# A change to a kernel

A Trainium2 kernel in raw Bass. Each change is traced through the code before it is run; then its result is given, and at the end why.

## The inputs

The reference program's inputs, by name, type and shape:

~~~text
L0_attn_x: float32 [32, 256, 128]
L0_attn_Wqkv: float32 [128, 384]
L0_attn_bqkv: float32 [384]
L0_attn_W1p: float32 [128, 64]
L0_attn_W2p: float32 [128, 64]
L0_attn_plucker_scale: float32 [16]
L0_attn_Wout: float32 [128, 128]
L0_attn_bout: float32 [128]
L0_ffn_weight_q: int8 [128, 128]
L0_ffn_weight_scale: float32 [128]
L0_ffn_bias: float32 [128]
L1_attn_Wc_down: float32 [128, 64]
L1_attn_Wq_up: float32 [64, 128]
L1_attn_Wkv_up: float32 [64, 16]
L1_attn_Wc_proj: float32 [128, 128]
L1_ffn_wqkv: float32 [2, 128, 1536]
L1_ffn_q_scale: float32 [2, 64]
L1_ffn_k_scale: float32 [2, 64]
L1_ffn_wo: float32 [2, 512, 128]
L1_ffn_ln_g: float32 [2, 128]
L1_ffn_ln_b: float32 [2, 128]
L1_ffn_w1: float32 [2, 128, 682]
L1_ffn_b1: float32 [2, 682]
L1_ffn_w2: float32 [2, 341, 128]
L1_ffn_b2: float32 [2, 128]
~~~

## The kernel

This version passes the check below. Parts that the changes do not touch are left out, as marked.

~~~python
from contextlib import ExitStack
import concourse.bass as bass
from concourse import mybir
P = 128
T = 256
NT = T // P
D = 128
H = 16
DH = D // H
R = 4
G = H // R
W = P // R
QC = 64
NC = T // QC
DEPTH = 4
QDEPTH = 6
LAG = 2
SEGS = 4
LATEST = 8
ONE = DH + 6
HW = DH + 1
NL = 6
HL = H * NL
WH = 8
WD = 64
INNER = WH * WD
WIN = 64
NW = T // WIN
HP = WH // 2
HID = 341
HCH = [(0, 128), (128, 128), (256, HID - 256)]
LN_EPS = 1e-5
Q_EPS = 1e-6
LINE_EPS2 = 1e-24
ROUND = 12582912.0
ALU = mybir.AluOpType
ACT = mybir.ActivationFunctionType
AX = mybir.AxisListType.X
# ... lines 39 to 41 left out
def build(nc, ins, out, NB, phases=("A", "B", "C0", "D0", "C1", "D1"), debug=None):
    ctx = ExitStack()
    with ctx:
        def sb(name, shape, dt=F32):
            return ctx.enter_context(nc.sbuf_tensor(name, shape, dt))
        NCONST = 19
        NSETUP = 7
        SECOND = NB + 1
# ... lines 50 to 56 left out
        def S(name):
            name = goes_on.get(name, (name,))[0]
            if name not in sems:
                sems[name] = ctx.enter_context(nc.semaphore(name))
            return sems[name]
        def at(name, count):
            return count + goes_on.get(name, (name, 0))[1] * NB
        def seen(count):
            return not isinstance(count, int) or count > 0
        def carry(eng):
            eng.sem_inc(S("carried"), 1)
        def scratch(name):
            return nc.dram_tensor(name, (NB * T, D), F32, kind="Internal").ap()
# ... lines 70 to 72 left out
        def tile_of(dram, b):
            return dram[bass.ds(b * T, T), :].rearrange("(t p) d -> p t d", p=P)
        nat = ctx.enter_context(nc.psum_tensor("nat", [P, 4, 512], F32))
        t_ps = ctx.enter_context(nc.psum_tensor("t_ps", [P, 2, 512], F32))
        bank6, bank7 = (ctx.enter_context(nc.psum_tensor(f"bank{k}", [P, 512], F32)) for k in (6, 7))
        bank4, bank5 = t_ps[:, 0], t_ps[:, 1]
        query_ps, key_ps = nat, t_ps
        ident = sb("ident", [P, P])
        ident_bf = sb("ident_bf", [P, P], BF16)
        tri_T = sb("tri_T", [P, W])
        tri = sb("tri", [P, 2, 2, QC], BF16)
        one_row = sb("one_row", [P, 1])
        neg_half = sb("neg_half", [P, 64])
# ... lines 86 to 132 left out
        lrn = sb("lrn", [P, NT * H])
        qT = sb("qT", [P, QDEPTH, G, T])
        kT = sb("kT", [P, QDEPTH, G, T])
        v_blk = sb("v_blk", [P, QDEPTH, NC, R, 2, W])
        negmax = sb("negmax", [P, R, 2, NC])
        negmax_T = sb("negmax_T", [P, W])
        pT = sb("pT", [P, 2, 2 * R * QC * (1 + 2 + 3 + 4)])
        part = sb("part", [P, 2 * T])
        inv = sb("inv", [P, NT * 2 * R, 2])
# ... lines 142 to 171 left out
        on = sb("on", [P, NT, INNER])
# ... lines 173 to 190 left out
        def bc(ap, n):
            return ap.unsqueeze(len(ap.shape)).broadcast_to(list(ap.shape) + [n])
        def pipeline(eng, step):
            def on(i):
                return tuple(0 <= i + s < NB for s in (1, 0, -1, -2))
            for i in range(-1, NB + 2):
                step(i, i % 2, on(i))
        def causal_pipeline(eng, parts):
            for g in range(-1, SECOND + NB + LATEST):
                for seg in range(SEGS):
                    for layer, part in enumerate(parts):
                        i = g - SECOND * layer
                        if i >= -1:
                            part(i, seg, lambda s: 0 <= i - s < NB,
                                 lambda s: -LAG * layer <= i - s < NB - LAG * (1 - layer))
        def key_chunk(jc):
            return T - QC * jc, 2 * R * (T * jc - QC * jc * (jc - 1) // 2)
        def query_unit(u):
            return NC - 1 - u // 2, u % 2
        def key_unit(u):
            return NC - 1 - query_unit(u)[0], 1 - u % 2
        def layer_of(n):
            return n // NB
        QUERY_AHEAD, KEY_AHEAD = 1, 0
        def query_bank(r):
            return query_ps[:, r]
        def key_bank(r):
            return key_ps[:, r % 2]
        def sp_causal(sp, layer):
            base = layer * NB
            def load(i, n, m):
                if layer == 1:
                    sp.wait_ge(S("stored"), 16 * (i + 1))
                    carry(sp)
                if seen(n - 3):
                    sp.wait_ge(S("xn"), n - 3)
                    carry(sp)
                if seen(n):
                    sp.wait_ge(S("xl"), 16 * n)
                    carry(sp)
                sp.dma_start(xt[:, m], tile_of(x_in if layer == 0 else x1_d, i)).then_inc(S("xl"), 16)
            def load_again(i, n, m):
                if seen(n - 3):
                    sp.wait_ge(S("res_a" if layer == 0 else "added"), n - 3)
                    carry(sp)
                if seen(n):
                    sp.wait_ge(S("xr"), 16 * n)
                    carry(sp)
                sp.dma_start(xr[:, m], tile_of(x_in if layer == 0 else x1_d, i)).then_inc(S("xr"), 16)
            def maxima_in(n, m):
                sp.wait_ge(S("ntr"), n + 1)
                carry(sp)
                for j in range(2):
                    for half in range(2):
                        rows = QC * j + W * half
                        to = qT[ONE:P:W, n % QDEPTH, 2 * j:2 * j + 2].rearrange("p k (c h w) -> p (k c) h w", c=NC, h=2)
                        sp.dma_start(to[:, :, half], negmax_T[rows:rows + W]).then_inc(S("neg"), 16)
            def xn_out(i, n, m):
                sp.wait_ge(S("xn"), n + 1)
                carry(sp)
                if seen(i):
                    sp.wait_ge(S("xn_stored"), 16 * i)
                    carry(sp)
                sp.dma_start(tile_of(xn_d, i), xn[:, m]).then_inc(S("xn_stored"), 16)
            def store(i, n, m):
                sp.wait_ge(S("added"), n + 1)
                carry(sp)
                if seen(n):
                    sp.wait_ge(S("stored"), 16 * n)
                    carry(sp)
                sp.dma_start(tile_of(x1_d if layer_of(n) == 0 else x2_d, n % NB), res[:, m]).then_inc(S("stored"), 16)
            def step(i, seg, on, late):
                def at_stage(s):
                    return i - s, base + i - s, (base + i - s) % DEPTH
                if (layer, seg) == (0, 0):
                    if on(4):
                        maxima_in(*at_stage(4)[1:])
                elif (layer, seg) == (0, 1):
                    if on(4):
                        load_again(*at_stage(4))
                elif (layer, seg) == (0, 2):
                    if on(-1):
                        load(*at_stage(-1))
                    if late(6):
                        store(*at_stage(6))
                elif (layer, seg) == (1, 0):
                    if on(5):
                        load_again(*at_stage(5))
                elif (layer, seg) == (1, 1):
                    if on(3):
                        maxima_in(*at_stage(3)[1:])
                elif (layer, seg) == (1, 2):
                    if on(-1):
                        load(*at_stage(-1))
                    if late(5):
                        store(*at_stage(5))
                elif (layer, seg) == (1, 3):
                    if on(0):
                        xn_out(*at_stage(0))
            return step
        x_in = ins["x"]
        def natural(dram, b):
            return dram[bass.ds(b * T, T), :].rearrange("(t p) d -> p t d", p=P)
        def load_shifted(sp, src, i, par, name):
            half = D // 2
            sp.dma_start(hs[:, par, :, 0:half], natural(src, i)[:, :, 0:half]).then_inc(S(name), 16)
            sp.dma_start(hs[1:P, par, 0, half:D], src[bass.ds(i * T, P - 1), half:D]).then_inc(S(name), 16)
            sp.dma_start(hs[:, par, 1, half:D], src[bass.ds(i * T + P - 1, P), half:D]).then_inc(S(name), 16)
# ... lines 299 to 369 left out
        def _(sp):
# ... lines 371 to 386 left out
            for layer in range(2):
                if f"C{layer}" not in phases:
                    continue
                if layer == 1:
# ... lines 391 to 401 left out
                sp.wait_ge(S("c_stored"), 16 * NB * (layer + 1))
                if f"D{layer}" not in phases:
                    continue
                pipeline(sp, sp_ffn(sp, layer))
# ... lines 406 to 413 left out
        def pool_causal(pool, layer):
            base = layer * NB
            tt = nc.gpsimd.tensor_tensor
            def rstd_of(n, m):
                pool.wait_ge(S("vare"), n + 1)
                tt(rstd[:], vare[:], neg_half[:, 0:NT], ALU.pow).then_inc(S("rstd"), 1)
            def line_differences(n, m):
                pool.wait_ge(S("prod"), n + 1)
                if seen(n):
                    pool.wait_ge(S("ql"), n)
                tt(lines[:], prod[:, 0], prod[:, 1], ALU.subtract).then_inc(S("lines"), 1)
            def line_squares(n, m):
                pool.wait_ge(S("lines"), n + 1)
                if seen(n):
                    pool.wait_ge(S("lss_raw"), n)
                tt(lines2[:], lines[:], lines[:], ALU.mult).then_inc(S("lines2"), 1)
            def line_norms(n, m):
                pool.wait_ge(S("lss"), n + 1)
                if seen(n):
                    pool.wait_ge(S("ql"), n)
                tt(lrn[:], lss[:], neg_half[:, 0:NT * H], ALU.pow).then_inc(S("lrn"), 1)
            def key_lines(n, m):
                pool.wait_ge(S("ql"), n + 1)
                tt(lines_of(ka, m), lines_of(qa, m, True), j_coef[:], ALU.mult).then_inc(S("kl"), 1)
            def residual_a(n, m):
                pool.wait_ge(S("xr"), 16 * (n + 1))
                if seen(n - 3):
                    pool.wait_ge(S("stored"), 16 * (n - 3))
                tt(res[:, m], xr[:, m], bias1[:], ALU.add).then_inc(S("res_a"), 1)
            def residual_b(n, m):
                pool.wait_ge(S("ffn"), n + 1)
                pool.wait_ge(S("res_a"), n + 1)
                tt(res[:, m], res[:, m], ffn[:, m], ALU.add).then_inc(S("res_out"), 1)
            def step(i, seg, on, late):
                def do(what, s, *args):
                    if on(s):
                        what(*args, base + i - s, (base + i - s) % DEPTH)
                if (layer, seg) == (0, 0):
                    do(rstd_of, 0)
                    do(residual_b, 5)
                    do(line_norms, 2)
                elif (layer, seg) == (0, 3):
                    do(key_lines, 2)
                    do(residual_a, 4)
                    do(line_differences, 1)
                    do(line_squares, 1)
                elif (layer, seg) == (1, 0):
                    do(rstd_of, 0)
            return step
        def pool_window(pool, layer):
            base = layer * NB
            tt = nc.gpsimd.tensor_tensor
            def step(i, par, on):
                if not on[1]:
                    return
                n = base + i
                def add_halves(t, a):
                    pool.wait_ge(S(f"c_rot{t}{a}"), n + 1)
                    tt(rot[:, t, a], rot[:, t, a], rot2[:, t, a], ALU.add).then_inc(S(f"c_rs{t}{a}"), 1)
# ... lines 473 to 491 left out
        def pool_ffn(pool, layer):
            base = layer * NB
            tt = nc.gpsimd.tensor_tensor
            def step(i, par, on):
                ahead, front, core, last = on
                n, nf = base + i - 1, base + i
                if core:
# ... lines 499 to 503 left out
                    else:
                        if seen(n):
                            pool.wait_ge(S("d_res"), at("d_res", n))
                        tt(hb[:], hx[:, 1 - par], b2[:], ALU.add).then_inc(S("d_hb"), 1)
                        if seen(i if not isinstance(i, int) else i):
                            pool.wait_ge(S("d_hb"), i if not isinstance(i, int) else i)
                        if seen(16 * i):
                            pool.wait_ge(S("d_x2"), 16 * i)
# ... lines 512 to 515 left out
                        pool.wait_ge(S("d_hn"), at("d_hn", nf + 1))
                    tt(drstd[:], dvare[:], neg_half[:, 0:NT], ALU.pow).then_inc(S("d_rstd"), 1)
            return step
        def lines_of(tile, m, turned=False):
            ap = tile[:, m].rearrange("p t h w -> p (t h) w")
            if not turned:
                return ap[:, :, DH:DH + NL]
            last = ap[:, :, DH + NL - 1:DH + NL]
            return bass.AP(last.tensor, last.offset, [list(last.ap[0]), [W, NT * H], [-1, NL]])
        @block.gpsimd
        def _(pool):
            nc.gpsimd.memset(neg_half[:], -0.5).then_inc(S("setup"), 1)
            nc.gpsimd.memset(v_blk[:], 0.0).then_inc(S("setup"), 1)
            nc.gpsimd.memset(qa[:], 0.0).then_inc(S("setup"), 1)
            nc.gpsimd.memset(ka[:], 0.0).then_inc(S("setup"), 1)
            pool.wait_ge(S("setup"), 4)
            for j in range(2):
                sums = v_blk[QC * j:QC * j + QC].rearrange("p m c r k w -> p (m c r k) w")
                nc.gpsimd.memset(sums[:, :, HW * j + DH:HW * j + DH + 1], 1.0).then_inc(S("setup"), 1)
                pool.wait_ge(S("setup"), 5 + j)
            nc.gpsimd.memset(ka[:].rearrange("p m t h w -> p (m t h) w")[:, :, ONE:ONE + 1], 1.0).then_inc(S("setup"), 1)
            pool.wait_ge(S("setup"), NSETUP)
            pool.wait_ge(S("consts_done"), 1)
            causal_pipeline(pool, [pool_causal(pool, layer) for layer in range(2)])
            for layer in range(2):
                if f"C{layer}" in phases:
                    if layer == 0:
                        pool.wait_ge(S("room"), 1)
                        nc.gpsimd.memset(wv[:], 1.0).then_inc(S("w_zeros"), 1)
                        nc.gpsimd.memset(hs[:], 0.0).then_inc(S("w_zeros"), 1)
                    pipeline(pool, pool_window(pool, layer))
                if f"D{layer}" in phases:
                    pipeline(pool, pool_ffn(pool, layer))
        mm = nc.tensor.matmul
        def pe_causal(pe, layer):
            base = layer * NB
            tr = nc.tensor.transpose
            def mask(tile, columns, which, r, j):
                rows = slice(QC * (r // 2), QC * (r // 2) + QC)
                mm(tile[QC * j:QC * j + QC, columns[0]:columns[1]].rearrange("p (k s) -> p k s", k=2)[:, :, columns[2]:columns[2] + QC],
                   ident_bf[rows, rows], tri[rows, which], start=True, stop=False, skip_group_check=True,
                   tile_position=(QC * (r // 2), QC * j))
            def query_scores(u, n, r, j, k):
                c, g, keys = query_unit(u)[0], 2 * j + k, QC * (query_unit(u)[0] + 1)
                return mm(query_bank(r)[QC * j:QC * j + QC, keys * k:keys * k + keys], qT[W * r:W * r + W, n % QDEPTH, g, QC * c:QC * c + QC],
                          kT[W * r:W * r + W, n % QDEPTH, g if layer == 0 else 0, 0:keys], start=False, stop=True,
                          skip_group_check=True, tile_position=(W * r, QC * j))
            def key_scores(u, n, r, j, k):
                jc, g, qs = key_unit(u)[0], 2 * j + k, key_chunk(key_unit(u)[0])[0]
                return mm(key_bank(r)[QC * j:QC * j + QC, qs * k:qs * k + qs],
                          kT[W * r:W * r + W, n % QDEPTH, g if layer_of(n) == 0 else 0, QC * jc:QC * jc + QC],
                          qT[W * r:W * r + W, n % QDEPTH, g, QC * jc:T], start=False, stop=True,
                          skip_group_check=True, tile_position=(W * r, QC * j))
            def scores(u, n, has_queries, has_keys):
                old = n - LAG
                if has_queries:
                    if u == 0:
                        pe.wait_ge(S("q_out"), 2 * n + 2)
                        pe.wait_ge(S("k_out"), 2 * n + 2)
                    if seen(8 * n + u - QUERY_AHEAD):
                        pe.wait_ge(S("max"), 8 * n + u - QUERY_AHEAD)
                if has_keys:
                    if u == 0:
                        pe.wait_ge(S("neg"), 64 * (old + 1))
                    if seen(8 * old + u - KEY_AHEAD):
                        pe.wait_ge(S("e"), 8 * old + u - KEY_AHEAD)
                (c, rp), (jc, kp) = query_unit(u), key_unit(u)
                keys, qs = QC * (c + 1), key_chunk(jc)[0]
                carry(pe)
                for r in range(2):
                    for j in range(2):
                        if has_queries:
                            mask(query_bank(2 * rp + r), (0, 2 * keys, QC * c), 0, 2 * rp + r, j)
                        if has_keys:
                            mask(key_bank(2 * kp + r), (0, 2 * qs, 0), 1, 2 * kp + r, j)
                for k in range(2):
                    for r in range(2):
                        for j in range(2):
                            if has_queries:
                                last_q = query_scores(u, n, 2 * rp + r, j, k)
                            if has_keys:
                                last_k = key_scores(u, old, 2 * kp + r, j, k)
                if has_queries:
                    last_q.then_inc(S("nat"), 1)
                if has_keys:
                    last_k.then_inc(S("t"), 1)
            def values(c, n, m):
                pe.wait_ge(S("e"), 8 * n + 2 * c + 2)
                if c == 0:
                    pe.wait_ge(S("v_out"), n + 1)
                    if seen(n):
                        pe.wait_ge(S("added"), n)
                jc = key_unit(2 * c)[0]
                qs, p0 = key_chunk(jc)
                for k in range(2):
                    for r in range(R):
                        at0 = p0 + qs * (2 * r + k)
                        last = mm(bank6[W * r:W * r + W, T * k + QC * jc:T * k + T], v_blk[:, n % QDEPTH, jc, r, k],
                                  pT[:, n % 2, at0:at0 + qs], start=(c == 0 and k == 0), stop=(c == NC - 1),
                                  skip_group_check=True, tile_position=(0, W * r))
                if c == NC - 1:
                    last.then_inc(S("pv"), 1)
            def part_T(n, m):
                pe.wait_ge(S("part"), n + 1)
                for t in range(NT):
                    for k in range(2):
                        last = tr(bank6[:, P * (2 * t + k):P * (2 * t + k) + P], part[:, T * k + P * t:T * k + P * t + P], ident[:])
                last.then_inc(S("part_T"), 1)
            def heads_out_T(n, m):
                pe.wait_ge(S("heads_out"), n + 1)
                for t in range(NT):
                    last = tr(bank6[:, P * t:P * t + P], heads_out[:, t], ident[:])
                last.then_inc(S("oT_ps"), 1)
            def project(n, m):
                pe.wait_ge(S("oT"), n + 1)
                for t in range(NT):
                    last = mm(bank6[:, D * t:D * t + D], oT[:, P * t:P * t + P],
                              (w_out if layer_of(n) == 0 else w_proj)[:], start=True, stop=True)
                last.then_inc(S("y"), 1)
            def tokens_T(n, m):
                if layer == 0:
                    pe.wait_ge(S("xq"), n + 1)
                    if seen(n - 1):
                        pe.wait_ge(S("k_out"), 2 * (n - 1))
                else:
                    pe.wait_ge(S("xn"), n + 1)
                    pe.wait_ge(S("k_out"), 2 * NB)
                    pe.wait_ge(S("q_out"), 2 * n)
                for t in range(NT):
                    last = tr(bank7[:, P * t:P * t + P], xn[:, m, t], ident[:])
# ... lines 646 to 650 left out
            def heads(n, m):
                pe.wait_ge(S("xT"), n + 1)
                for t in range(NT):
                    last = mm(bank7[:, T * t:T * t + T], xnT[:, m, P * t:P * t + P], w_qk[:], start=True, stop=True)
                last.then_inc(S("qk_ps"), 1)
            def line_points(n, m):
                pe.wait_ge(S("qk_out"), n + 1)
                for t in range(NT):
                    last = mm(bank7[:, P * t:P * t + P], xnT[:, m, P * t:P * t + P], w_p[:].rearrange("p a h c -> p (a h c)"),
                              start=True, stop=True)
                last.then_inc(S("L_ps"), 1)
            def values_of(n, m):
                pe.wait_ge(S("pl"), n + 1)
                for jc in range(NC):
                    for j in range(2):
                        mm(bank7[QC * j:QC * j + QC, QC * jc:QC * jc + QC], xnT[:, m, QC * jc:QC * jc + QC],
                           w_v[:].rearrange("p (r c) -> p r c", r=R)[:, :, 2 * DH * j:2 * DH * j + 2 * DH],
                           start=True, stop=True, skip_group_check=True, tile_position=(0, QC * j))
                for t in range(NT):
                    last = mm(bank7[:, T + D * t:T + D * t + D], xqT[:, m, P * t:P * t + P], w_int[:],
                              start=True, stop=True, skip_group_check=True)
                last.then_inc(S("v_ps"), 1)
            def heads_T(tile, jg, n, m, out):
                for g in (2 * jg, 2 * jg + 1):
                    for t in range(NT):
                        c0 = T * (g % 2) + P * t
                        last = tr(bank7[:, c0:c0 + P], tile[:, m, t, R * g:R * g + R], ident[:])
                last.then_inc(S(out), 1)
            def queries_T(jg, n, m):
                if jg == 0:
                    pe.wait_ge(S("ql"), n + 1)
                    pe.wait_ge(S("ffn"), min(n + 2, NB))
                else:
                    pe.wait_ge(S("q_out"), 2 * n + 1)
                heads_T(qa, jg, n, m, "q_ps")
            def keys_T(jg, n, m):
                if jg == 0:
                    pe.wait_ge(S("kl"), n + 1)
                    pe.wait_ge(S("q_out"), 2 * n + 2)
                else:
                    pe.wait_ge(S("k_out"), 2 * n + 1)
                heads_T(ka, jg, n, m, "k_ps")
            def latent(n, m):
                pe.wait_ge(S("xT"), n + 1)
                mm(bank7[0:64, 0:T], wc_down[:], xnT[:, m], start=True, stop=True).then_inc(S("lat_ps"), 1)
            def latent_kv_K(n, m):
                pe.wait_ge(S("lat_out"), n - base + 1)
                mm(bank7[:, 0:T], wk_up[:], latT[:, m], start=True, stop=True, skip_group_check=True)
            def latent_kv_V(n, m):
                for jc in range(NC):
                    for j in range(2):
                        last = mm(bank7[QC * j:QC * j + QC, T + QC * jc:T + QC * jc + QC], latT[:, m, QC * jc:QC * jc + QC],
                                  wv_up[:].unsqueeze(1).broadcast_to([64, 2 * R, DH]),
                                  start=True, stop=True, skip_group_check=True, tile_position=(0, QC * j))
                last.then_inc(S("v_ps"), 1)
            def latent_q(jg, n, m):
                if jg == 0:
                    pe.wait_ge(S("v_out"), n + 1)
                    pe.wait_ge(S("k_out"), 2 * n + 2)
                else:
                    pe.wait_ge(S("q_out"), 2 * n + 1)
                for g in (2 * jg, 2 * jg + 1):
                    last = mm(bank7[:, T * (g % 2):T * (g % 2) + T], wq_up[:, g], latT[:, m], start=True, stop=True,
                              skip_group_check=True)
                last.then_inc(S("q_ps"), 1)
            def step(i, seg, on, late):
                def do(what, s, *args):
                    if what is scores:
                        if on(s) or late(s + LAG):
                            scores(*args, base + i - s, on(s), late(s + LAG))
                    elif on(s):
                        what(*args, base + i - s, (base + i - s) % DEPTH)
                def do_late(what, s, *args):
                    if late(s):
                        what(*args, base + i - s, (base + i - s) % DEPTH)
                if (layer, seg) == (0, 0):
# ... lines 727 to 732 left out
                    do(scores, 3, 0)
                elif (layer, seg) == (0, 1):
                    do_late(part_T, 6)
                    do(tokens_T, 1)
                    do(scores, 3, 1)
                    do_late(heads_out_T, 6)
                    do(heads, 1)
                elif (layer, seg) == (0, 2):
                    do(scores, 3, 2)
                    do_late(project, 6)
# ... lines 743 to 745 left out
                    do_late(values, 5, 0)
                elif (layer, seg) == (0, 3):
                    do(scores, 3, 4)
                    do(queries_T, 2, 0)
                    do(scores, 3, 5)
                    do(queries_T, 2, 1)
                    do_late(values, 5, 1)
                elif (layer, seg) == (1, 0):
                    do_late(values, 5, 2)
                    do_late(values, 5, 3)
# ... lines 756 to 758 left out
                    do(scores, 2, 1)
                elif (layer, seg) == (1, 1):
                    do_late(heads_out_T, 5)
                    do(latent, 1)
                    do(scores, 2, 2)
                    do_late(project, 5)
                    do(latent_kv_K, 1)
                elif (layer, seg) == (1, 2):
                    do(scores, 2, 3)
                    do(latent_kv_V, 1)
                    do_late(values, 4, 0)
                    do(scores, 2, 4)
                    do(latent_q, 1, 0)
                elif (layer, seg) == (1, 3):
                    do(scores, 2, 5)
                    do_late(values, 4, 1)
# ... lines 775 to 777 left out
            return step
        slot_bank = [[nat[:, 2 * k + j] for j in range(2)] for k in range(2)]
        gate_bank = [slot_bank[0][0], slot_bank[0][1], slot_bank[1][0]]
        unit_ps = [nat[:, 2 * t:2 * t + 2] for t in range(NT)]
        front_bank = (bank4, bank5, bank6, bank7)
        def head_out(t):
            return unit_ps[t][:, :, 0:HP * (WD + 1)].rearrange("p r (h d) -> p r h d", h=HP)
        def pe_window(pe, layer):
            base = layer * NB
            tr = nc.tensor.transpose
            def score(t, n, par):
# ... lines 789 to 796 left out
                for r in range(2):
                    for j in range(2):
                        rows = slice(WD * r, WD * r + WD)
                        mm(ps[WIN * j:WIN * j + WIN, r], ident_bf[rows, rows], wmask_bf[rows, min(2 * t + j, 1)],
                           start=True, stop=False, skip_group_check=True, tile_position=(WD * r, WIN * j))
                for hp in range(HP):
                    for r in range(2):
                        for j in range(2):
                            w, rows = 2 * t + j, slice(WD * r, WD * r + WD)
                            k0, k1 = WIN * max(w - 1, 0), WIN * w + WIN
                            last = mm(ps[WIN * j:WIN * j + WIN, r, hp, 0:k1 - k0], wqT[rows, par, hp, WIN * w:WIN * w + WIN],
                                      wkT[rows, par, hp, k0:k1], start=False, stop=True, skip_group_check=True,
                                      tile_position=(WD * r, WIN * j))
                last.then_inc(S(f"c_score{t}"), 1)
            def probs_T(t, n):
                pe.wait_ge(S(f"c_exp{t}"), at(f"c_exp{t}", n + 1))
                for r in range(2):
                    for hp in range(HP):
                        last = tr(unit_ps[t][:, r, P * hp:P * hp + P], wprobs[:, t, r, hp], ident[:])
                last.then_inc(S(f"c_pT_ps{t}"), 1)
            def values(t, n, par):
                pe.wait_ge(S(f"c_pT{t}"), at(f"c_pT{t}", n + 1))
                if t == 0:
                    pe.wait_ge(S("c_v0"), n + 1)
                else:
                    pe.wait_ge(S("c_v1"), at("c_v1", n + 1))
                    pe.wait_ge(S("c_vm"), 32 * (n + 1))
                for r in range(2):
                    for hp in range(HP):
                        for j in range(2):
                            tokens = ((0, 0), (2, 1))[t][j]
                            last = mm(head_out(t)[WIN * j:WIN * j + WIN, r, hp], wpT[:, t, r, hp, WIN * j:WIN * j + WIN],
                                      wv[:, par, tokens, 2 * hp + r], start=True, stop=True, skip_group_check=True,
                                      tile_position=(0, WIN * j))
                last.then_inc(S(f"c_pv{t}"), 1)
            def out_T(t, n):
                pe.wait_ge(S(f"c_on{t}"), at(f"c_on{t}", n + 1))
                for hp in range(HP):
                    last = tr(unit_ps[t][:, 0, P * hp:P * hp + P], on[:, t, P * hp:P * hp + P], ident[:])
                last.then_inc(S(f"c_oT_ps{t}"), 1)
            def project(t, n):
                pe.wait_ge(S(f"c_oT{t}"), at(f"c_oT{t}", n + 1))
                for hp in range(HP):
                    last = mm(unit_ps[t][:, 1, 0:D], woT[:, t, hp], wo[:, hp],
                              start=(hp == 0), stop=(hp == HP - 1), skip_group_check=True)
                last.then_inc(S(f"c_y{t}"), 1)
            def qk(nf, t, a, par):
                k = 2 * (1 - a) + t
                if a == 1 and t == 1:
                    pe.wait_ge(S("c_hT"), nf + 1)
                free = f"c_qT{k}" if k < 2 else f"c_kT{k - 2}"
                if seen(nf):
                    pe.wait_ge(S(free), nf)
                mm(front_bank[k][:], hT[:, par, P * t:P * t + P], w3[:, INNER * a:INNER * a + INNER],
                   start=True, stop=True).then_inc(S(f"c_qk{t}{a}"), 1)
            def val(nf, t, par):
                pe.wait_ge(S(f"c_rot{t}1"), nf + 1)
                mm(front_bank[t][:], hT[:, par, P * t:P * t + P], w3[:, 2 * INNER:3 * INNER],
                   start=True, stop=True).then_inc(S(f"c_v{t}_ps"), 1)
            def heads_T(nf, a):
                for j in range(2):
# ... lines 858 to 872 left out
            def hidden_T(nf, par):
                pe.wait_ge(S("c_hs"), 48 * (nf + 1))
                if seen(nf):
                    pe.wait_ge(S("c_kT1"), nf)
                for t in range(NT):
                    last = tr(front_bank[3][:, P * t:P * t + P], hs[:, par, t], ident[:])
                last.then_inc(S("c_xT"), 1)
# ... lines 880 to 918 left out
        def pe_ffn(pe, layer):
            base = layer * NB
            def step(i, par, on):
                ahead, front, core, last = on
                n, nf, no, cp = base + i - 1, base + i, base + i - 2, 1 - par
                if core:
# ... lines 925 to 927 left out
                    for c, (c0, m) in enumerate(HCH):
                        mm(gate_bank[c][0:m, 0:T], w1[:, HID + c0:HID + c0 + m],
                           hnT[:, cp], start=True, stop=True, skip_group_check=True).then_inc(S(f"d_g{c}"), 1)
                if front:
                    pe.wait_ge(S("d_hn"), at("d_hn", nf + 1))
# ... lines 933 to 955 left out
        def _(pe):
            pe.wait_ge(S("consts_done"), 1)
            mm(bank6[:, 0:D], b_vrow[:], w_out[:], start=True, stop=True).then_inc(S("bv_ps"), 1)
            pe.wait_ge(S("setup_dve"), 1)
            causal_pipeline(pe, [pe_causal(pe, layer) for layer in range(2)])
# ... lines 961 to 971 left out
        def act_causal(act, layer):
            base = layer * NB
            copy = nc.scalar.copy
            def exponentials(u, n, m):
                act.wait_ge(S("t"), 8 * n + u + 1)
                if seen(n - 1):
                    act.wait_ge(S("pv"), n - 1)
                jc, kp = key_unit(u)
                qs, p0 = key_chunk(jc)
                p0 += 4 * qs * kp
                nc.scalar.activation(pT[:, n % 2, p0:p0 + 4 * qs].rearrange("p (r s) -> p r s", r=2),
                                     key_ps[:, :, 0:2 * qs], ACT.Exp).then_inc(S("e"), 1)
            def part_out(n, m):
                act.wait_ge(S("pv"), n + 1)
                if seen(n):
                    act.wait_ge(S("part_T"), n)
                copy(part[:], bank6[:]).then_inc(S("part"), 1)
            def transposed_out(n, m):
                act.wait_ge(S("oT_ps"), n + 1)
                if seen(n):
                    act.wait_ge(S("y"), n)
                copy(oT[:], bank6[:, 0:T]).then_inc(S("oT"), 1)
# ... lines 994 to 1006 left out
            def points_out(n, m):
                act.wait_ge(S("L_ps"), n + 1)
                if seen(n - 1):
                    act.wait_ge(S("prod"), n - 1)
                copy(pl[:, n % 2].rearrange("p a (t h) c -> p t a (h c)", t=NT),
                     bank7[:, 0:T].rearrange("p (t a c) -> p t a c", t=NT, a=2)).then_inc(S("pl"), 1)
            def values_out(n, m):
                act.wait_ge(S("v_ps"), n + 1)
                if seen(n - QDEPTH + 1):
                    act.wait_ge(S("pv"), n - QDEPTH + 1)
                for j in range(2):
                    rows = slice(QC * j, QC * j + QC)
                    first = v_blk[rows, n % QDEPTH, 0, 0, 0, HW * j:HW * j + 1]
                    to = bass.AP(first.tensor, first.offset, [list(first.ap[0]), [2 * W, NC * R], [W, 2], [1, DH]])
                    c0 = 0 if layer == 0 else T
                    last = copy(to, bank7[rows, c0:c0 + T].rearrange("p (a k d) -> p a k d", k=2, d=DH))
                last.then_inc(S("v_out"), 1)
            def queries_out(jg, n, m):
                act.wait_ge(S("q_ps"), 2 * n + jg + 1)
                if seen(n - QDEPTH + 1):
                    act.wait_ge(S("t"), 8 * (n - QDEPTH + 1))
                copy(qT[:, n % QDEPTH, 2 * jg:2 * jg + 2].rearrange("p g t -> p (g t)"), bank7[:]).then_inc(S("q_out"), 1)
            def keys_out(jg, n, m):
                act.wait_ge(S("k_ps"), 2 * n + jg + 1)
                if seen(n - QDEPTH + 1):
                    act.wait_ge(S("t"), 8 * (n - QDEPTH + 1))
                copy(kT[:, n % QDEPTH, 2 * jg:2 * jg + 2].rearrange("p g t -> p (g t)"), bank7[:]).then_inc(S("k_out"), 1)
            def key_out(n, m):
                act.wait_ge(S("v_ps"), n + 1)
                if seen(n - QDEPTH + 1):
                    act.wait_ge(S("t"), 8 * (n - QDEPTH + 1))
                nc.scalar.activation(kT[:, n % QDEPTH, 0], bank7[:, 0:T], ACT.Identity, bias=one_row[:]).then_inc(S("k_out"), 2)
            def step(i, seg, on, late):
                def do(what, s, *args):
                    if on(s):
                        what(*args, base + i - s, (base + i - s) % DEPTH)
                def do_late(what, s, *args):
                    if late(s):
                        what(*args, base + i - s, (base + i - s) % DEPTH)
# ... lines 1046 to 1089 left out
            def softmax(t, n, par):
                act.wait_ge(S(f"c_bias{t}"), at(f"c_bias{t}", n + 1))
                for r in range(2):
                    for hp in range(HP):
                        h = 2 * hp + r
                        last = nc.scalar.activation(wprobs[:, t, r, hp], unit_ps[t][:, r, P * hp:P * hp + P], ACT.Exp,
                                                    bias=wbias[:, t, r, hp:hp + 1], scale=q_rn[:, par, t, h:h + 1])
                last.then_inc(S(f"c_exp{t}"), 1)
            def probs_out(t, n):
                act.wait_ge(S(f"c_pT_ps{t}"), at(f"c_pT_ps{t}", n + 1))
                copy(wpT[:, t].rearrange("p r h q -> p (r h q)"),
                     unit_ps[t].rearrange("p r k -> p (r k)")).then_inc(S(f"c_pT{t}"), 1)
            def out_T(t, n):
                act.wait_ge(S(f"c_oT_ps{t}"), at(f"c_oT_ps{t}", n + 1))
                copy(woT[:, t].rearrange("p h q -> p (h q)"), unit_ps[t][:, 0]).then_inc(S(f"c_oT{t}"), 1)
            def square(nf, t, a):
                act.wait_ge(S(f"c_qk{t}{a}"), nf + 1)
                if seen(nf):
                    act.wait_ge(S("c_ss_raw"), at("c_ss_raw", 2 * nf - a))
                nc.scalar.activation(sq[:, a, t], front_bank[2 * (1 - a) + t][:], ACT.Square).then_inc(S(f"c_sq{t}{a}"), 1)
            def val_out(nf, t, par):
                act.wait_ge(S(f"c_v{t}_ps"), at(f"c_v{t}_ps", nf + 1))
                if seen(nf - 1):
                    act.wait_ge(S("c_pv1"), at("c_pv1", nf - 1))
                    act.wait_ge(S("c_vm"), 32 * (nf - 1))
                copy(wv[:, par, t, :, 0:WD], front_bank[t][:].rearrange("p (h d) -> p h d", h=WH)).then_inc(S(f"c_v{t}"), 1)
            def heads_out(nf, a, par):
                for j in range(2):
                    act.wait_ge(S(f"c_T{a}{j}"), nf + 1)
                    if seen(nf - 1):
                        act.wait_ge(S("c_score1"), at("c_score1", nf - 1))
                    copy((wkT if a else wqT)[:, par, 2 * j:2 * j + 2].rearrange("p h t -> p (h t)"),
                         front_bank[2 * a + j][:]).then_inc(S(f"c_kT{j}" if a else f"c_qT{j}"), 1)
# ... lines 1123 to 1178 left out
        def _(act):
            causal_pipeline(act, [act_causal(act, layer) for layer in range(2)])
            for layer in range(2):
                if f"C{layer}" in phases:
                    pipeline(act, act_window(act, layer))
                if f"D{layer}" in phases:
                    act.wait_ge(S("w_ready"), layer + 1)
                    pipeline(act, act_ffn(act, layer))
        def dve_causal(dve, layer):
            base = layer * NB
            v = nc.vector
            def negmax_of(u, n, m):
                dve.wait_ge(S("nat"), 8 * n + u + 1)
                if u == 0 and seen(n):
                    dve.wait_ge(S("ntr"), n)
                c, rp = query_unit(u)
                keys = QC * (c + 1)
                v.tensor_reduce(negmax[:, 2 * rp:2 * rp + 2, :, c],
                                query_ps[:, 2 * rp:2 * rp + 2, 0:2 * keys].rearrange("p r (k s) -> p r k s", k=2), axis=AX,
                                op=ALU.max, negate=True).then_inc(S("max"), 1)
            def negmax_rows(n, m):
                dve.wait_ge(S("max"), 8 * n + 8)
                if seen(n):
                    dve.wait_ge(S("neg"), 64 * n)
                v.transpose(negmax_T[:], negmax[:].rearrange("p r k c -> p (r k c)")).then_inc(S("ntr"), 1)
            def divide_a(n, m):
                dve.wait_ge(S("part_T"), n + 1)
                both = bank6[:].rearrange("p (a w) -> p a w", w=W)[:, :, 0:2 * HW].rearrange("p a (j d) -> p a j d", d=HW)
                v.reciprocal(inv[:], both[:, :, :, DH]).then_inc(S("inv"), 1)
            def divide_b(n, m):
                dve.wait_ge(S("inv"), n + 1)
                both = bank6[:].rearrange("p (a w) -> p a w", w=W)[:, :, 0:2 * HW].rearrange("p a (j d) -> p a j d", d=HW)
                for t in range(NT):
                    some = slice(2 * R * t, 2 * R * t + 2 * R)
                    last = v.tensor_tensor(heads_out[:, t].rearrange("p (j a d) -> p a j d", j=2, d=DH), both[:, some, :, 0:DH],
                                           bc(inv[:, some], DH), ALU.mult)
                last.then_inc(S("heads_out"), 1)
            def add_out(n, m):
                dve.wait_ge(S("y"), n + 1)
                if layer_of(n) == 0:
                    dve.wait_ge(S("res_out"), n + 1)
                else:
                    dve.wait_ge(S("xr"), 16 * (n + 1))
                    if seen(n - 3):
                        dve.wait_ge(S("stored"), 16 * (n - 3))
                v.tensor_tensor(res[:, m].rearrange("p t d -> p (t d)"), bank6[:, 0:T],
                                (res if layer_of(n) == 0 else xr)[:, m].rearrange("p t d -> p (t d)"),
                                ALU.add).then_inc(S("added"), 1)
            def norm_a(n, m):
                dve.wait_ge(S("xl"), 16 * (n + 1))
                for t in range(NT):
                    last = v.bn_stats(stats[:, t], xt[:, m, t])
                last.then_inc(S("stats"), 1)
                dve.wait_ge(S("stats"), n + 1)
                carry(dve)
                for t in range(NT):
                    last = v.bn_aggr(mv[:, t], stats[:, t])
                last.then_inc(S("mv"), 1)
                dve.wait_ge(S("mv"), n + 1)
                v.tensor_scalar(vare[:], mv[:, :, 1], LN_EPS, None, ALU.add).then_inc(S("vare"), 1)
            def norm_b(n, m):
                dve.wait_ge(S("rstd"), n + 1)
                if seen(n - 3):
                    dve.wait_ge(S("X_ps"), n - 3)
                if layer == 1:
                    if seen(n - base - 3):
                        dve.wait_ge(S("xn_stored"), 16 * (n - base - 3))
                for t in range(NT):
                    last = v.tensor_scalar(xn[:, m, t], xt[:, m, t], mv[:, t, 0:1], rstd[:, t:t + 1],
                                           ALU.subtract, ALU.mult)
                last.then_inc(S("xn"), 1)
            def norm_c(n, m):
                dve.wait_ge(S("xn"), n + 1)
                v.tensor_reduce(amax[:], xn[:, m], axis=AX, op=ALU.max, apply_absolute_value=True).then_inc(S("amax"), 1)
                dve.wait_ge(S("amax"), n + 1)
                v.tensor_scalar(xscale[:, m], amax[:], Q_EPS, 1.0 / 127.0, ALU.max, ALU.mult).then_inc(S("xscale"), 1)
                dve.wait_ge(S("xscale"), n + 1)
                v.reciprocal(xinv[:], xscale[:, m]).then_inc(S("xinv"), 1)
# ... lines 1257 to 1262 left out
            def heads_in(n, m):
                dve.wait_ge(S("qk_ps"), n + 1)
                if seen(n - 3):
                    dve.wait_ge(S("k_ps"), 2 * (n - 3))
                ps = bank7[:].rearrange("p (t a h d) -> p a t h d", t=NT, a=2, h=H)
                b = b_qk[:].rearrange("p t (a h d) -> p a t h d", a=2, h=H)
                v.tensor_tensor(qa[:, m, :, :, 0:DH], ps[:, 0], b[:, 0], ALU.add)
                v.tensor_tensor(ka[:, m, :, :, 0:DH], ps[:, 1], b[:, 1], ALU.add).then_inc(S("qk_out"), 1)
            def line_products(n, m):
                dve.wait_ge(S("pl"), n + 1)
                if seen(n):
                    dve.wait_ge(S("lines"), n)
                for a, b0, count, c0 in ((0, 1, 3, 0), (1, 2, 2, 3), (2, 3, 1, 5)):
                    other = pl[:, n % 2, 1, :, b0:b0 + 1]
                    turned = bass.AP(other.tensor, other.offset, [list(other.ap[0]), [-4 * NT * H, 2], [4, NT * H], [1, count]])
                    last = v.tensor_tensor(prod[:, :, :, c0:c0 + count],
                                           pl[:, n % 2, :, :, a:a + 1].broadcast_to([P, 2, NT * H, count]), turned, ALU.mult)
                last.then_inc(S("prod"), 1)
            def line_sums(n, m):
                dve.wait_ge(S("lines2"), n + 1)
                if seen(n):
                    dve.wait_ge(S("lrn"), n)
                v.tensor_reduce(lss[:], lines2[:], axis=AX, op=ALU.add).then_inc(S("lss_raw"), 1)
                dve.wait_ge(S("lss_raw"), n + 1)
                v.tensor_scalar(lss[:], lss[:], LINE_EPS2, None, ALU.max).then_inc(S("lss"), 1)
            def query_lines(n, m):
                dve.wait_ge(S("lrn"), n + 1)
                v.tensor_tensor(lines_of(qa, m), lines[:], bc(lrn[:], NL), ALU.mult).then_inc(S("ql"), 1)
            def ffn_out(n, m):
                dve.wait_ge(S("v_out"), n + 1)
                if seen(n - 3):
                    dve.wait_ge(S("res_out"), n - 3)
                for t in range(NT):
                    last = v.scalar_tensor_tensor(ffn[:, m, t], bank7[:, T + D * t:T + D * t + D], xscale[:, m, t:t + 1],
                                                  ws_b[:], ALU.mult, ALU.mult)
                last.then_inc(S("ffn"), 1)
            def latent_out(n, m):
                dve.wait_ge(S("lat_ps"), n - base + 1)
                if seen(n - 3):
                    dve.wait_ge(S("q_ps"), 2 * (n - 3))
                v.tensor_copy(latT[:, m], bank7[0:64, 0:T]).then_inc(S("lat_out"), 1)
            def step(i, seg, on, late):
                def do(what, s, *args):
                    if on(s):
                        what(*args, base + i - s, (base + i - s) % DEPTH)
                def do_late(what, s, *args):
                    if late(s):
                        what(*args, base + i - s, (base + i - s) % DEPTH)
# ... lines 1311 to 1354 left out
        def dve_window(dve, layer):
# ... lines 1356 to 1375 left out
            def square_sums(nf, a):
# ... lines 1377 to 1386 left out
                dve.wait_ge(S("c_ss_raw"), at("c_ss_raw", count + 1))
                v.tensor_scalar(wss[:, a], wss[:, a], LINE_EPS2, None, ALU.max).then_inc(S("c_ss"), 1)
            def negmax_of(t, n, par):
                dve.wait_ge(S(f"c_score{t}"), at(f"c_score{t}", n + 1))
                v.tensor_reduce(wnegmax[:, t].rearrange("p r h -> p (r h)"),
                                unit_ps[t].rearrange("p r (h k) -> p (r h) k", h=HP), axis=AX, op=ALU.max,
                                negate=True).then_inc(S(f"c_max{t}"), 1)
                dve.wait_ge(S(f"c_max{t}"), at(f"c_max{t}", n + 1))
                dve.wait_ge(S("c_rn"), at("c_rn", n + 1))
                v.tensor_tensor(wbias[:, t], wnegmax[:, t], q_rn[:, par, t].rearrange("p (h r) -> p r h", r=2),
                                ALU.mult).then_inc(S(f"c_bias{t}"), 1)
            def divide(t, n):
                dve.wait_ge(S(f"c_pv{t}"), at(f"c_pv{t}", n + 1))
                v.reciprocal(winv[:, t], head_out(t)[:, :, :, WD]).then_inc(S(f"c_inv{t}"), 1)
                dve.wait_ge(S(f"c_inv{t}"), at(f"c_inv{t}", n + 1))
                v.tensor_tensor(on[:, t].rearrange("p (h r d) -> p r h d", h=HP, r=2), head_out(t)[:, :, :, 0:WD],
                                bc(winv[:, t], WD), ALU.mult).then_inc(S(f"c_on{t}"), 1)
            def add_out(t, n, par):
                dve.wait_ge(S(f"c_y{t}"), n + 1)
                if t == 0:
                    dve.wait_ge(S("c_hx"), 16 * (n + 1))
                    if seen(16 * (n - 1)):
                        dve.wait_ge(S("c_stored"), 16 * (n - 1))
                v.tensor_tensor(hy[:, par, t], unit_ps[t][:, 1, 0:D], hx[:, par, t],
                                ALU.add).then_inc(S(f"c_added{t}"), 1)
# ... lines 1412 to 1526 left out
def laid_out(i):
    import numpy as np
    f = np.float32
    PI, PJ = [0, 0, 0, 1, 1, 2], [1, 2, 3, 2, 3, 3]
# ... lines 1531 to 1534 left out
    two = lambda a: np.concatenate([a, a], axis=1)
# ... lines 1536 to 1549 left out
    a["j_coef"] = rows(np.repeat(np.tile(np.asarray(i["L0_attn_plucker_scale"]), NT), NL).reshape(NT * H, NL))
    a["j_sign"] = rows(np.tile(np.array([1, -1, 1, 1, -1, 1], f), (NT * H, 1)))
# ... lines 1552 to 1566 left out
    a["mask_f"] = np.tile(tri, (R, 1)).astype(f)
# ... lines 1568 to 1573 left out
    both = lambda x, y: np.concatenate([x, y], axis=1)
# ... lines 1575 to 1579 left out
    a["wmask_f"] = np.tile(m, (2, 1)).astype(f)
    for l in range(2):
# ... lines 1582 to 1584 left out
        qs, ks = g("q_scale"), g("k_scale")
        swap = lambda x: np.concatenate([x[hd:], x[:hd]])
        a[f"qk_sc_{l}"] = rows(np.tile(np.stack([qs, swap(qs), ks, swap(ks)]), (NT, 1, 1)))
# ... lines 1588 to 1594 left out
        a[f"b2_{l}"] = rows(np.tile(g("b2"), (NT, 1)))
        a[f"lgb_{l}"] = np.stack([g("ln_g"), g("ln_b")], axis=1)
    return {k: np.ascontiguousarray(x) for k, x in a.items()}
def kernel(**inputs):
# ... lines 1599 to 1604 left out
    ins = {k: nc.dram_tensor(f"in_{k}", a.shape, mybir.dt.from_np(a.dtype), kind="ExternalInput").ap()
           for k, a in arrays.items()}
    out = nc.dram_tensor("out_0", (nb * T, D), F32, kind="ExternalOutput").ap()
# ... lines 1608 to 1611 left out
~~~

## The check

Each version is built for the chip and then run in the instruction-level simulator with its race detector on. The run must end, and the outputs must be finite and agree with the reference within bounds. A version can fail by a data race, a semaphore race, a deadlock, NaN or inf, wrong values, a read of memory that it has not written, or a refusal by the build. The simulator fills memory that was never written with NaN and refuses most reads of bytes that still belong to an earlier tile.

## Change 1, to the kernel above

~~~diff
--- before.py
+++ after.py
@@ -239,6 +239,8 @@
                 sp.dma_start(xr[:, m], tile_of(x_in if layer == 0 else x1_d, i)).then_inc(S("xr"), 16)
             def maxima_in(n, m):
                 sp.wait_ge(S("ntr"), n + 1)
+                if n < LAG:
+                    sp.wait_ge(S("beside"), 8 * n + 8)
                 carry(sp)
                 for j in range(2):
                     for half in range(2):
@@ -558,7 +560,7 @@
             def query_scores(u, n, r, j, k):
                 c, g, keys = query_unit(u)[0], 2 * j + k, QC * (query_unit(u)[0] + 1)
                 return mm(query_bank(r)[QC * j:QC * j + QC, keys * k:keys * k + keys], qT[W * r:W * r + W, n % QDEPTH, g, QC * c:QC * c + QC],
-                          kT[W * r:W * r + W, n % QDEPTH, g if layer == 0 else 0, 0:keys], start=False, stop=True,
+                          kT[W * r:W * r + W, n % QDEPTH, g if layer_of(n) == 0 else 0, 0:keys], start=False, stop=True,
                           skip_group_check=True, tile_position=(W * r, QC * j))
             def key_scores(u, n, r, j, k):
                 jc, g, qs = key_unit(u)[0], 2 * j + k, key_chunk(key_unit(u)[0])[0]
@@ -567,14 +569,21 @@
                           qT[W * r:W * r + W, n % QDEPTH, g, QC * jc:T], start=False, stop=True,
                           skip_group_check=True, tile_position=(W * r, QC * j))
             def scores(u, n, has_queries, has_keys):
-                old = n - LAG
+                old = n - LAG if has_keys else n
+                new = n if has_queries else old
                 if has_queries:
                     if u == 0:
                         pe.wait_ge(S("q_out"), 2 * n + 2)
                         pe.wait_ge(S("k_out"), 2 * n + 2)
                     if seen(8 * n + u - QUERY_AHEAD):
                         pe.wait_ge(S("max"), 8 * n + u - QUERY_AHEAD)
+                elif u == 0:
+                    pe.wait_ge(S("max"), 8 * 2 * NB)
+                if not has_keys and seen(8 * n + u):
+                    pe.wait_ge(S("beside"), 8 * n + u)
                 if has_keys:
+                    if 8 * old + u == 0:
+                        pe.wait_ge(S("beside"), 8 * LAG)
                     if u == 0:
                         pe.wait_ge(S("neg"), 64 * (old + 1))
                     if seen(8 * old + u - KEY_AHEAD):
@@ -584,20 +593,19 @@
                 carry(pe)
                 for r in range(2):
                     for j in range(2):
-                        if has_queries:
-                            mask(query_bank(2 * rp + r), (0, 2 * keys, QC * c), 0, 2 * rp + r, j)
-                        if has_keys:
-                            mask(key_bank(2 * kp + r), (0, 2 * qs, 0), 1, 2 * kp + r, j)
+                        mask(query_bank(2 * rp + r), (0, 2 * keys, QC * c), 0, 2 * rp + r, j)
+                        mask(key_bank(2 * kp + r), (0, 2 * qs, 0), 1, 2 * kp + r, j)
                 for k in range(2):
                     for r in range(2):
                         for j in range(2):
-                            if has_queries:
-                                last_q = query_scores(u, n, 2 * rp + r, j, k)
-                            if has_keys:
-                                last_k = key_scores(u, old, 2 * kp + r, j, k)
-                if has_queries:
+                            last_q = query_scores(u, new, 2 * rp + r, j, k)
+                            last_k = key_scores(u, old, 2 * kp + r, j, k)
+                if not has_keys:
                     last_q.then_inc(S("nat"), 1)
-                if has_keys:
+                    last_k.then_inc(S("beside"), 1)
+                else:
+                    if has_queries:
+                        last_q.then_inc(S("nat"), 1)
                     last_k.then_inc(S("t"), 1)
             def values(c, n, m):
                 pe.wait_ge(S("e"), 8 * n + 2 * c + 2)
~~~

### Trace

**Step 1. The diff, hunk by hunk.**
- `maxima_in`: for `n < LAG` SP also waits `beside >= 8n + 8` before the DMAs into the `ONE` rows of `qT`.
- `query_scores`: the `kT` group index follows `layer_of(n)` instead of `layer`.
- `scores`, head: `old` becomes `n` when there are no keys, and `new` becomes `old` when there are no queries. New waits: `max >= 16*NB`, `beside >= 8n + u`, `beside >= 16`.
- `scores`, body: both masks and both products are always issued, so `query_ps` (four banks of `nat`) and `key_ps` (banks 4 and 5) are written in every unit.
- `scores`, end: without keys, `nat` rises on `last_q` and the new `beside` on `last_k`. Otherwise `t` rises as before, and `nat` only with queries.

**Step 2. Which units are fillers?** `late(s + LAG)` for layer 0 is `0 <= i-s-2 < NB-2`, so keys exist for i-s = 2..NB-1 and are missing for n = 0 and 1. For layer 1 it is `-2 <= i-s-2 < NB`, so keys exist for i-s = 0..NB+1, while queries end at NB-1. Key fillers are thus n = 0, 1 (16 units). Query fillers are n = 2NB, 2NB+1, with `old` = `new` = 2NB-2, 2NB-1. The values of `beside` run from 1 to 16, matching `8 * LAG`.

**Step 3. Operands of the key fillers.** At n = 0, u = 0 PE waits `q_out >= 2` and `k_out >= 2`, so both group pairs of `qT` and `kT` slot 0 are written by `queries_out` and `keys_out`. `layer_of(0)` is 0, so groups 0..3 of `kT` are read, all written. The `ONE` row of `qT` comes from the full copy of `bank7`, whose source `qa` was memset. At n = 1 the waits are 4 and 4, slot 1. No unwritten byte is read.

**Step 4. Can SP overwrite the `ONE` rows while a key filler reads them?** `maxima_in(0)` writes slot 0. `ntr >= 1` follows `max >= 8`, hence `nat` 8. But `last_q` is issued before `last_k`, so `nat` 8 does not cover the last key filler. The added `beside >= 8` does: it is attached to `last_k` of u = 7, and the Trainium skill's TensorE page states that matmuls start and complete in program order. For n = 1 the wait is 16. For n = 2 and up there is no key filler on the new tile, only queries covered by `ntr`. Closed.

**Step 5. Does that wait hang?** `beside` 8 comes from the same unit whose `last_q` gives `nat` 8, and `ntr` 1 needed that already. PE needs `neg >= 64` only at n = 2, u = 0, after unit 7 of n = 0. No cycle is added.

**Step 6. Bank conflicts on key banks.** Key bank `r % 2` is written by the products from row tile 32*r, and `kp` alternates: u = 0 uses row tiles 64 and 96, u = 1 uses 0 and 32, in the same banks. The skill's PSUM page says writes from different row tiles of one tiling mode into one bank and quadrant raise a collision, and that software must order them. Does a filler have such an order? Unit (0,1) waits `beside >= 1`, unit (0,2) waits 2, unit (1,0) waits 8, unit (1,7) waits 15. Each means the previous unit's last key product is complete. The first true key unit has `8*old + u == 0`, where `seen(0)` is false and no `e` wait exists, and `beside >= 16` stands there. From then on `e >= 8*old + u` means ACT has read the previous unit. Inside a unit each key bank takes one row tile for both k, and the mask's 64-row tile is in another tiling mode than that 32-row tile. Closed for all transitions.

**Step 7. ACT against fillers on banks 4 and 5.** `exponentials` needs `t >= 1`, given by the first true key unit after all 16 fillers. No earlier printed reader of `key_ps` exists in this phase.

**Step 8. Query fillers on `nat`.** At n = 2NB, u = 0 the earlier readers are `negmax_of` for all units. The old rule with `QUERY_AHEAD` gives only 8n + u - 1; the new branch waits `max >= 16*NB`, the final value, so DVE has finished with `nat`. Units 1..7 and n = 2NB+1 need no more, since no query unit follows and `nat` is not incremented. PE-to-PE reuse: bank r always takes row tile 32*r for its products and 64*(r//2) for its masks, and `e >= 8*old + u` puts the whole previous unit, whose `last_q` precedes `last_k`, behind it. Closed.

**Step 9. Operands of the query fillers.** `new` = 2NB-2, `layer_of` is 1, so `kT` group 0 is read, written by `key_out`. With the old `layer == 0` the result would be the same here. `qT` `ONE` rows come from SP, and `neg >= 64*(old + 1)` at u = 0 covers them. Reuse of `qT`/`kT` slots waits `t >= 8*(n-5)`, and filler reads precede the `last_k` that raises `t`; fillers at n = 0, 1 precede every `t`. True query units in layer 1 use `new = n >= NB`, group 0 as before.

**Step 10. Could `max >= 16*NB` hang?** It needs `negmax_of` u = 7 of n = 2NB-1. That unit was issued before. The next unit, u = 1, would in steady flow wait for `max >= 8n`, the same event, so the demand moves forward only across the gap between u = 0 and u = 1. `step` on DVE and three PE lines there are left out, so the gap cannot be fully traced; a hang would need DVE to wait, before that reduction, on work PE issues in that gap.

**Step 11. Outputs.** `nat`, `t` and `max` keep their counts. The extra products reach no reader: key banks are restarted by a `start=True` mask before each true unit. Later `nat` writes in the window phase are PE's own, and the printed `negmax_of` there waits on `c_score`. Values are finite sums; no `Exp` reads them.

**Step 12. New semaphore.** `beside` is one more name. The Trainium skill's limit is 256 per core; the full count is not printed, and `goes_on` shows some names are shared. The printed names are well below that limit. PSUM and SBUF do not grow.

**Step 13. Weighing.** The riskiest new access is the key filler's read of `qT` `ONE` rows beside the maxima DMA, closed by `sp.wait_ge(S("beside"), 8 * n + 8)`; next is the row-tile change at the first true key unit, closed by `beside >= 8 * LAG`. What remains is the untraceable DVE order at the tail and the semaphore count. The forecast is that the version passes.

Verdict before the run: it passes the check (chance of passing: 84 in 100).

### Result

The version passed the check. It also gave the right result on a Trainium2 chip.

## Why change 1 passed

A near version failed with a data race:

~~~text
PsumBankConflict: PSUM bank conflict (core 0): PE WRITE(t_ps) and the earlier PE WRITE(t_ps) both use PSUM bank 4, partitions 0-31, and nothing orders them: the earlier instruction is PE instruction #55 and engine PE is only synchronized with PE instructions through #53. PSUM collision: two Tensor Engine matmuls from different row tiles (stationary operands at SBUF partitions 64 and 0, tiling mode 64x64) write the same PSUM bank quadrant (partitions 0-63 and 0-63) without ordering. The PE array runs different row tiles of one tiling mode concurrently; on trn2 this is NRT error 1004 (PSUM_COLLISION) at 4 or more fp32 columns per matmul and silently wrong sums at 1-2 columns.
[cut]
~~~

From that version to this one:

~~~diff
--- before.py
+++ after.py
@@ -240,4 +240,6 @@
             def maxima_in(n, m):
                 sp.wait_ge(S("ntr"), n + 1)
+                if n < LAG:
+                    sp.wait_ge(S("beside"), 8 * n + 8)
                 carry(sp)
                 for j in range(2):
@@ -577,6 +579,10 @@
                         pe.wait_ge(S("max"), 8 * n + u - QUERY_AHEAD)
                 elif u == 0:
-                    pe.wait_ge(S("max"), 8 * n)
+                    pe.wait_ge(S("max"), 8 * 2 * NB)
+                if not has_keys and seen(8 * n + u):
+                    pe.wait_ge(S("beside"), 8 * n + u)
                 if has_keys:
+                    if 8 * old + u == 0:
+                        pe.wait_ge(S("beside"), 8 * LAG)
                     if u == 0:
                         pe.wait_ge(S("neg"), 64 * (old + 1))
@@ -596,5 +602,6 @@
                             last_k = key_scores(u, old, 2 * kp + r, j, k)
                 if not has_keys:
-                    last_k.then_inc(S("nat"), 1)
+                    last_q.then_inc(S("nat"), 1)
+                    last_k.then_inc(S("beside"), 1)
                 else:
                     if has_queries:
~~~

The fragile place is the reuse of key banks 4 and 5 by the filler units, which ACT never reads, so no `e` count orders them. In unit (n, u) = (0, 0) `kp` is 1 and the masks load `ident_bf` from partition 64. In unit (0, 1) `kp` is 0 and they load from partition 0, into the same `key_bank`.

In the near version the only candidate wait there, `max`, has the count 8·0+1−1 = 0 and is skipped. The message reports PE against PE on bank 4, row tiles 64 and 0, mode 64x64. It names no source lines, so those two units' masks are the likely pair.

This version waits `beside >= 8 * n + u`, raised by the previous unit's `last_k`, and `beside >= 8 * LAG` = 16 before the first true key unit. The message states the deciding rule, and the Trainium skill's PSUM page agrees: software must order writes from different row tiles of one tiling mode into one bank and quadrant.

Since `nat` now rises on `last_q`, it no longer covers the last key read. The new wait in `maxima_in` does, before SP overwrites the `ONE` rows of `qT`.

The near version's `max >= 8 * n` would also ask for 8·(2·NB+1) at n = 2·NB+1, while `max` ends at 16·NB. That would hang; not run. The final value 16·NB is reachable.

The trace in hindsight. The forecast was right. Step 6 decided it: it found the row-tile change between units and closed it with `beside` 1 to 15, then 16. Step 4 closed the `ONE` row overwrite, and step 8 the tail wait at 16·NB.

Step 10 rested on left-out lines of `step`, step 12 on a semaphore count that is not printed, and step 11 was brief on the window phase's first writes to `nat`. The passing run settles the hang and semaphore doubts for the size tested. The chip run separately gave the right result.

To carry over. When filler matmuls write PSUM banks that no other engine reads, check every change of row tile within one tiling mode in a bank and quadrant for a completion wait or an explicit drain, since the reader's semaphore that normally orders the reuse is absent. If the increment moves to an earlier matmul, recheck which later operand reads it used to cover.
